# A change to a kernel

A Trainium2 kernel in raw Bass. Each change is traced through the code before it is run; then its result is given, and at the end why.

## The inputs

From the reference program:

~~~python
kernel_name = 'mk_conv_preact_d2_conv_nchw256_75f7cd'
~~~

The reference program's inputs, by name, type and shape:

~~~text
x: float32 [4, 256, 64, 64]
L0_conv_Wq: float32 [32, 256]
L0_conv_bq: float32 [32]
L0_conv_Wk: float32 [32, 256]
L0_conv_bk: float32 [32]
L0_conv_Wv: float32 [256, 256]
L0_conv_bv: float32 [256]
L0_conv_gamma: float32 [1]
L1_conv_w1: float32 [32, 256]
L1_conv_b1: float32 [32]
L1_conv_g1: float32 [32]
L1_conv_be1: float32 [32]
L1_conv_m1: float32 [32]
L1_conv_v1: float32 [32]
L1_conv_w2: float32 [256, 528]
L1_conv_b2: float32 [256]
L1_conv_g2: float32 [256]
L1_conv_be2: float32 [256]
L1_conv_m2: float32 [256]
L1_conv_v2: float32 [256]
~~~

## The kernel

This version passes the check below. Parts that the changes do not touch are left out, as marked.

~~~python
from contextlib import ExitStack
import concourse.bass as bass
from concourse import mybir
B, C, HW = 4, 256, 4096
CK = C // 8
MID = 32
PAIRS = MID * (MID + 1) // 2
P = 128
CH = 512
NCH = HW // CH
NT = HW // P
QT = CH // P
H2 = C // P
GROUP = 8
REM = PAIRS - 4 * P
W2C = 4 * P + 96
GN_EPS = 1e-5
BN_EPS = 1e-5
GN_MAX = 182.0
TINY = 1e-30
F16_TOP = 2.0 ** 15
QK_TOP = 2.0 ** 14
M_ROWS = (2.0 ** 14, 2.0 ** 3)
LO = 2.0 ** 11
EXP_SHIFT = 8.0
SLOTS = 4
LEAD = 5
V_BQ, V_BK, V_BV, V_GAMMA, V_B1, V_G1, V_BE1, V_M1, V_V1 = 0, 1, 2, 4, 5, 6, 7, 8, 9
V_B2, V_G2, V_BE2, V_M2, V_V2, V_FROW, V_N = 10, 12, 14, 16, 18, 20, 21
def build(nc, x, wq, wk, wv, w1, w2, vec, ident, gmean, sel, out):
    f32, f16 = mybir.dt.float32, mybir.dt.float16
    ACT = mybir.ActivationFunctionType
    ALU = mybir.AluOpType
    AX = mybir.AxisListType.X
    ds = bass.ds
    ctx = ExitStack()
    with ctx:
        def sb(name, shape, dt):
            return ctx.enter_context(nc.sbuf_tensor(name, shape, dt))
        def sem(name):
            return ctx.enter_context(nc.semaphore(name))
        xa = sb("xa", [P, H2, HW], f32)
        xs = sb("xs", [P, H2, HW], f32)
        xh = sb("xh", [P, H2, HW], f16)
        xl = sb("xl", [P, H2, HW], f16)
        fst = sb("fst", [P, HW], f16)
        gst = sb("gst", [P, HW], f16)
        xn = sb("xn", [P, 2, H2, CH], f32)
        hth = sb("hth", [P, NT, C + 1], f16)
        htl = sb("htl", [P, NT, C], f16)
# ... lines 51 to 67 left out
        gve = [sb(f"gve{i}", [P, H2], f32) for i in range(2)]
        rstd = [sb(f"rstd{i}", [P, H2], f32) for i in range(2)]
        nbias = [sb(f"nbias{i}", [P, H2], f32) for i in range(2)]
        ht32 = htl[:].rearrange("p t c -> p (t c)").bitcast(f32)
        ht16 = htl[:].rearrange("p t c -> p (t c)")
# ... lines 73 to 98 left out
        exps = sb("exps", [P, 4], f32)
        carrier = sb("carrier", [P, 1], f32)
        spare = sb("spare", [P, 16], f32)
        bq = sb("bq", [96, 1], f32)
# ... lines 103 to 105 left out
        gbv = sb("gbv", [P, H2], f32)
        s1a = sb("s1a", [P, 1], f32)
        t1a = sb("t1a", [P, 1], f32)
        sc2 = sb("sc2", [P, H2], f32)
        t2 = sb("t2", [P, H2], f32)
        acc = [ctx.enter_context(nc.psum_tensor(f"acc{i}", [P, CH], f32)) for i in range(QT)]
        sps = [ctx.enter_context(nc.psum_tensor(f"sps{i}", [P, CH], f32)) for i in range(2)]
        tps = [ctx.enter_context(nc.psum_tensor(f"tps{i}", [P, CH], f32)) for i in range(2)]
# ... lines 114 to 117 left out
        set_dve = sem("set_dve")
        set_pool = sem("set_pool")
        set_pe = sem("set_pe")
        set_act = sem("set_act")
# ... lines 122 to 125 left out
        gn_pow = sem("gn_pow")
        gn_ok = sem("gn_ok")
        xh_ok = sem("xh_ok")
        xn_act, xn_dve = sem("xn_act"), sem("xn_dve")
        xl_ok = sem("xl_ok")
        f_mm, g_mm, h_mm = sem("f_mm"), sem("g_mm"), sem("h_mm")
        f_hi, g_hi, h_hi = sem("f_hi"), sem("g_hi"), sem("h_hi")
# ... lines 133 to 158 left out
            def __init__(self, eng, s, base=0):
                self.eng, self.s, self.base, self.n = eng, s, base, 0
            def __call__(self, ins):
                ins.then_inc(self.s, 1)
                self.n += 1
                self.eng.wait_ge(self.s, self.base + self.n)
        AHEAD = 3
        LAST_PIECES = [(t, NCH - 1) for t in range(QT)] + [(QT, NCH - 2), (QT, NCH - 1)]
        FIRST_LAST = (NCH - 1) * LEAD - 1
        NORM_AT = NCH - 4
        SPLITS = NT - QT + 1
        NLOADS = 9
        GN_STEPS = 6
        M_STEPS = 4
        xv = x.rearrange("b (h p) n -> b p h n", p=P)
        ov = out.rearrange("b (h p) n -> b p h n", p=P)
        R_BANK = [acc[1], acc[2], acc[3], tps[0], tps[1]]
        Y_BANK = acc[0]
        Z_BANK = sps
        (K_NQ, K_NK, K_PR, K_SUM, K_C2, K_A, K_BB, K_T, K_RS1, K_INV1, K_T1, K_YB, K_A2, K_AA, K_IA) = range(15)
        K_RV, K_RW, K_INV2, K_MX, K_U, K_W = 16, 18, 20, 22, 24, 26
        mark = {}
        def h_bank(c, k):
            return acc[2 * (c % 2) + k]
        @block.sync
        def _(sp):
# ... lines 185 to 187 left out
            for c in range(NCH):
                sp.dma_start(xa[:, :, c * CH:(c + 1) * CH], xv[0, :, :, c * CH:(c + 1) * CH]).then_inc(x_in[c], 16)
            def store(b, c):
                sp.wait_ge(res_ok, b * NCH + c + 1)
                sp.dma_start(ov[ds(b, 1), :, :, c * CH:(c + 1) * CH].rearrange("a p h n -> (a p) h n"),
                             og[:, c % 2]).then_inc(og_free[c % 2], 16)
            with sp.Fori(0, B - 1) as b:
                for c in range(NCH):
                    sp.wait_ge(x1_ok, 2 * (b * NCH + c + 1))
                    sp.dma_start(xa[:, :, c * CH:(c + 1) * CH],
                                 xv[ds(b + 1, 1), :, :, c * CH:(c + 1) * CH].rearrange("a p h n -> (a p) h n")
                                 ).then_inc(x_next, 16)
# ... lines 200 to 208 left out
        def _(dve):
            V = nc.vector
            s = Steps(dve, set_dve)
            def col(k, n=1, p=P):
                return sc[0:p, k:k + n]
            def vc(k, n=1, p=P):
                return vs[0:p, k:k + n]
            carried = [0]
            def carry_wait():
                carried[0] = (carried[0] + 1) % 16
                V.memset(spare[:, carried[0]:carried[0] + 1], 0.0)
            counted = [0]
            def first_stats():
                c, h = divmod(counted[0], H2)
                counted[0] += 1
                if h == 0:
                    dve.wait_ge(x_in[c], 16)
                ins = V.bn_stats(bst[0][:, h, c], xa[:, h, c * CH:(c + 1) * CH])
                if counted[0] == H2 * NCH:
                    ins.then_inc(st_ok, 1)
            def s2(ins):
                ins.then_inc(set_dve, 1)
                s.n += 1
                if counted[0] < H2 * NCH:
                    first_stats()
                dve.wait_ge(set_dve, s.n)
            def magnitude(o, v, least, step=s):
                step(V.scalar_tensor_tensor(o, v, -1.0, v, ALU.mult, ALU.max))
                step(V.tensor_scalar(o, o, least, None, ALU.add))
            s(V.memset(gst[96:P, :], 0.0))
            mark["zeros"] = s.n
            dve.wait_ge(w_in, 16 * NLOADS)
            dve.wait_ge(set_pool, 1)
            s(V.tensor_scalar(col(K_W), vc(V_V1), BN_EPS, None, ALU.add))
            s(V.tensor_scalar(col(K_W + 1, 2), vc(V_V2, 2), BN_EPS, None, ALU.add))
            mark["variances"] = s.n
            s(V.tensor_copy(idh[:], idn[:]))
            s(V.tensor_reduce(col(K_NQ, 1, 96), wqn[:], AX, ALU.add, apply_absolute_value=True))
            s(V.tensor_reduce(col(K_NK, 1, 96), wkn[:], AX, ALU.add, apply_absolute_value=True))
            magnitude(col(K_U, 2, 96), vc(V_BQ, 2, 96), TINY)
            s(V.tensor_tensor(col(K_NQ, 2, 96), col(K_NQ, 2, 96), col(K_U, 2, 96), ALU.add))
            s(V.tensor_tensor(col(K_PR, 1, 96), col(K_NQ, 1, 96), col(K_NK, 1, 96), ALU.mult))
            mark["bounds"] = s.n
            dve.wait_ge(set_pe, 1)
            s(V.tensor_scalar(esc[:], tps[1][:, 0:1], GN_MAX ** 2 / QK_TOP ** 2, None, ALU.mult))
            s(V.reciprocal(col(K_C2), esc[:]))
            s(V.reciprocal(col(K_BB, 1, 96), col(K_NQ, 1, 96)))
            s(V.scalar_tensor_tensor(col(K_T, 1, 96), col(K_NK, 1, 96), col(K_C2, 1, 96), col(K_BB, 1, 96),
                                     ALU.mult, ALU.mult))
            mark["ratio"] = s.n
            dve.wait_ge(set_pool, 3)
            s(V.reciprocal(col(K_T, 1, 96), col(K_A, 1, 96)))
            s(V.tensor_tensor(col(K_BB, 1, 96), col(K_T, 1, 96), col(K_C2, 1, 96), ALU.mult))
            s(V.tensor_scalar(wqn[:], wqn[:], col(K_A, 1, 96), None, ALU.mult))
            s(V.tensor_scalar(wkn[:], wkn[:], col(K_BB, 1, 96), None, ALU.mult))
            s(V.tensor_tensor(bq[:], vc(V_BQ, 1, 96), col(K_A, 1, 96), ALU.mult))
            s(V.tensor_tensor(bk[:], vc(V_BK, 1, 96), col(K_BB, 1, 96), ALU.mult))
            def moments(n, layer):
                g = Steps(dve, gn_dve, n * GN_STEPS)
                dve.wait_ge(st_ok, n + 1)
                carry_wait()
                for h in range(H2):
                    last = V.bn_aggr(bag[layer][:, h], bst[layer][:, h].rearrange("p c k -> p (c k)"))
                g(last)
                g(V.tensor_tensor(gmq[layer][:], bag[layer][:, :, 0], bag[layer][:, :, 0], ALU.mult))
                g(V.tensor_copy(gin[layer][:, :, 0], bag[layer][:, :, 0]))
                V.tensor_tensor(gin[layer][:, :, 1], bag[layer][:, :, 1], gmq[layer][:], ALU.add).then_inc(gn_in, 1)
            s(V.tensor_reduce(col(K_RV, 2), wvn, AX, ALU.add, apply_absolute_value=True))
            s(V.tensor_scalar(col(K_RV, 2), col(K_RV, 2), TINY, GN_MAX / F16_TOP, ALU.add, ALU.mult))
            s(V.reciprocal(col(K_RW, 2), col(K_RV, 2)))
            for h in range(H2):
                s(V.tensor_scalar(wvn[:, h], wvn[:, h], col(K_RW + h), None, ALU.mult))
            s(V.tensor_scalar(vout[:], col(K_RV, 2), vc(V_GAMMA), None, ALU.mult))
            s(V.tensor_scalar(gbv[:], vc(V_BV, 2), vc(V_GAMMA), None, ALU.mult))
            s(V.tensor_scalar(mw[:, 4], mw[:, 0], 0.0, col(K_C2), ALU.mult, ALU.add))
            s(V.tensor_scalar(mw[:, 4], mw[:, 4], EXP_SHIFT, None, ALU.mult))
            mark["scaled_qkv"] = s.n
            s2(V.tensor_reduce(col(K_MX, 2), w2n, AX, ALU.max, apply_absolute_value=True))
            s2(V.tensor_scalar(col(K_MX, 2), col(K_MX, 2), TINY, 2.0 ** -14, ALU.add, ALU.mult))
            s2(V.reciprocal(col(K_U, 2), col(K_MX, 2)))
            for h in range(H2):
                s2(V.tensor_scalar(w2n[:, h], w2n[:, h], col(K_U + h), None, ALU.mult))
            s2(V.tensor_reduce(col(K_RS1), w1n[:], AX, ALU.add, apply_absolute_value=True))
            s2(V.tensor_tensor(col(K_INV1), vc(V_G1), col(K_W), ALU.mult))
            s2(V.tensor_tensor(col(K_YB), col(K_RS1), col(K_INV1), ALU.mult))
            s2(V.tensor_scalar(col(K_RS1), col(K_RS1), TINY, 2.0 ** -7, ALU.add, ALU.mult))
            s2(V.reciprocal(col(K_U), col(K_RS1)))
            s2(V.tensor_scalar(w1n[:], w1n[:], col(K_U), None, ALU.mult))
            mark["scaled"] = s.n
            s2(V.tensor_tensor(col(K_T1), vc(V_B1), vc(V_M1), ALU.subtract))
            s2(V.scalar_tensor_tensor(col(K_T1), col(K_T1), col(K_INV1), vc(V_BE1), ALU.mult, ALU.add))
            magnitude(col(K_T), col(K_YB), 0.0, s2)
            s2(V.tensor_scalar(col(K_YB), col(K_T), GN_MAX, None, ALU.mult))
            magnitude(col(K_U), col(K_T1), 1e-15, s2)
            s2(V.tensor_tensor(col(K_YB), col(K_YB), col(K_U), ALU.add))
            s2(V.tensor_tensor(col(K_YB), col(K_YB), col(K_YB), ALU.mult))
            mark["squares"] = s.n
            dve.wait_ge(set_act, 1)
            V.tensor_tensor(wqT[:, 1], acc[0][:, 0:192].rearrange("p (h c) -> p h c", h=2), wqT[:, 0], ALU.subtract)
            V.tensor_tensor(wkT[:, 1], acc[1][:, 0:192].rearrange("p (h c) -> p h c", h=2), wkT[:, 0], ALU.subtract)
            s2(V.tensor_tensor(wvT[:, 1], acc[2][:].rearrange("p (h c) -> p h c", h=2), wvT[:, 0], ALU.subtract))
            mark["weights_qkv"] = s.n
            dve.wait_ge(set_pe, 4)
            s2(V.tensor_scalar(col(K_T), tps[1][:, 8:9], 1.0 / F16_TOP, None, ALU.mult))
            s2(V.reciprocal(col(K_A2), col(K_T)))
            mark["square"] = s.n
            s2(V.tensor_tensor(col(K_INV2, 2), vc(V_G2, 2), col(K_W + 1, 2), ALU.mult))
            s2(V.tensor_tensor(t2[:], vc(V_B2, 2), vc(V_M2, 2), ALU.subtract))
            s2(V.tensor_tensor(t2[:], t2[:], col(K_INV2, 2), ALU.mult))
            s2(V.tensor_tensor(t2[:], t2[:], vc(V_BE2, 2), ALU.add))
            s2(V.tensor_tensor(col(K_INV2, 2), col(K_INV2, 2), col(K_MX, 2), ALU.mult))
            while counted[0] < H2 * NCH:
                first_stats()
            moments(0, 0)
            dve.wait_ge(set_pool, 4)
            s2(V.tensor_tensor(col(K_T), col(K_AA), col(K_AA), ALU.mult))
            s2(V.reciprocal(col(K_IA), col(K_T)))
            s2(V.tensor_scalar(sc2[:], col(K_INV2, 2), col(K_IA), None, ALU.mult))
            s2(V.tensor_scalar(col(K_AA), col(K_AA), LO, None, ALU.mult))
            s2(V.tensor_tensor(col(K_T), col(K_INV1), col(K_RS1), ALU.mult))
            s2(V.tensor_tensor(s1a[:], col(K_T), col(K_AA), ALU.mult))
            s2(V.tensor_tensor(t1a[:], col(K_T1), col(K_AA), ALU.mult))
            def variance(n, layer):
                g = Steps(dve, gn_dve, n * GN_STEPS + 3)
                gs, gq, gv = gsb[layer], gmq[layer], gve[layer]
                dve.wait_ge(gn_pe, n + 1)
                g(V.tensor_copy(gs[:].rearrange("p h k -> p (h k)"), Y_BANK[:, 0:4]))
                g(V.tensor_tensor(gq[:], gs[:, :, 0], gs[:, :, 0], ALU.mult))
                g(V.tensor_tensor(gv[:], gs[:, :, 1], gq[:], ALU.subtract))
                V.tensor_scalar(gv[:], gv[:], 0.0, GN_EPS, ALU.max, ALU.add).then_inc(gn_var, 1)
            def bias(n, layer):
                dve.wait_ge(gn_pow, n + 1)
                V.scalar_tensor_tensor(nbias[layer][:], gsb[layer][:, :, 0], -1.0, rstd[layer][:], ALU.mult,
                                       ALU.mult).then_inc(gn_ok, 1)
            def normed(b, c):
                at = slice(c * CH, (c + 1) * CH)
                dve.wait_ge(xl_ok, (b * 2 + 1) * NCH + c + 1)
                for h in range(H2 if c < AHEAD else 1):
                    last = V.tensor_scalar(xn[:, c % 2, h], xs[:, h, at], rstd[1][:, h:h + 1], nbias[1][:, h:h + 1],
                                           ALU.mult, ALU.add)
                last.then_inc(xn_dve, 1)
            def query_low(n, c):
                at = slice(c * CH, (c + 1) * CH)
                dve.wait_ge(f_hi, n + 1)
                V.scalar_tensor_tensor(fst[64:96, at], sps[0][64:96, :], bq[64:96], fst[64:96, at],
                                       ALU.add, ALU.subtract).then_inc(f_lo, 1)
            def key_low(n, c):
                at = slice(c * CH, (c + 1) * CH)
                dve.wait_ge(g_hi, n + 1)
                V.scalar_tensor_tensor(gst[32:64, at], sps[1][32:64, :], bk[32:64], gst[32:64, at],
                                       ALU.add, ALU.subtract).then_inc(g_lo, 1)
            def value_low(n, c, k):
                dve.wait_ge(h_hi, 2 * n + k + 1)
                t = c * QT + 2 * k
                V.tensor_tensor(htl[:, t:t + 2], h_bank(c, k)[:].rearrange("p (t c) -> p t c", t=2),
                                hth[:, t:t + 2, 0:C], ALU.subtract).then_inc(h_lo, 1)
            def piece_max(n, tile, c, par):
                dve.wait_ge(t_mm, n + 1)
                V.reduce_max(mx[:, ds(tile, 1), c], tps[par][:], AX).then_inc(t_free, 1)
            def tile_max(n, tile, k):
                dve.wait_ge(t_free, n + 2)
                carry_wait()
                V.tensor_reduce(nm[:, k:k + 1], mx[:, ds(tile, 1)], AX, ALU.max, negate=True).then_inc(nm_ok, 1)
            def finish_block(n, J, half_):
                dve.wait_ge(o_mm, 2 * n + half_ + 1)
                at = ds(J * CH, CH)
                V.scalar_tensor_tensor(xs[:, half_, at], tps[1 - half_][:], vout[:, half_:half_ + 1],
                                       xa[:, half_, at], ALU.mult, ALU.add).then_inc(x1_ok, 1)
            def stats(n, J, half_):
                dve.wait_ge(x1_ok, 2 * n + half_ + 1)
                return V.bn_stats(bst[1][:, half_, ds(J, 1)].rearrange("p a k -> p (a k)"), xs[:, half_, ds(J * CH, CH)])
            def next_stats(b, c, h):
                dve.wait_ge(x_next, 16 * (b * NCH + c + 1))
                return V.bn_stats(bst[0][:, h, ds(c, 1)].rearrange("p a k -> p (a k)"), xa[:, h, ds(c * CH, CH)])
            def divide(b, J):
                n = b * NCH + J
                for j in range(QT):
                    if j + 1 < QT:
                        dve.wait_ge(acc_mm, n * (QT - 1) + j + 1)
                    else:
                        dve.wait_ge(p_free, SLOTS + (n + 1) * NT)
                    V.reciprocal(rinv[:, j:j + 1], acc[j][:, C:C + 1]).then_inc(rinv_ok, 1)
                for j in (2, 3):
                    dve.wait_ge(rinv_ok, n * QT + j + 1)
                    V.tensor_scalar(ot[:, j], acc[j][:, 0:C], rinv[:, j:j + 1], None, ALU.mult).then_inc(ot_dve, 1)
            def group(b, J, q, maxima=True, pending=True, finish=False, closing=False):
                k = J * QT + q
                T = b * (NT * NCH) + J * NT + q * 8
                N = b * (NT * NCH) + (k + LEAD) * 8
                for u in range(8):
                    dve.wait_ge(p32_ok, T + u + 1)
                    V.tensor_tensor(pl[:, u % SLOTS], p32[:, u % SLOTS], ph[:, u % SLOTS],
                                    ALU.subtract).then_inc(pl_ok, 1)
                    if closing and u == 7:
                        divide(b, J)
                    if u == 0 and pending:
                        piece_max(N - 1, k + LEAD - 1, 7, 1)
                        tile_max(N, k + LEAD - 1, (q + LEAD - 1) % QT)
                    if finish and u in (1, 2):
                        if u == 1:
                            dve.wait_ge(bv_ok, b + 1)
                        finish_block(b * NCH + J - 1, J - 1, u - 1)
                    if finish and u in (2, 3):
                        stats(b * NCH + J - 1, J - 1, u - 2)
                    if finish and u in (6, 7):
                        next_stats(b, J - 1, u - 6)
                    if maxima and u:
                        piece_max(N + u - 1, k + LEAD, u - 1, (u - 1) % 2)
            def products(n, g, par):
                rows = P if g < 4 else 96
                dve.wait_ge(sel_mm, 5 * n + g + 1)
                dve.wait_ge(y_ok, n + 1)
                V.tensor_tensor(pb[0:rows, g], ybig[0:rows, par], R_BANK[g][0:rows, :],
                                ALU.mult).then_inc(pb_ok, 1)
            def product_low(n, g):
                dve.wait_ge(qh_ok, 5 * n + g + 1)
                if g < 4:
                    V.scalar_tensor_tensor(ql[g], qh[g], -LO, pb[:, g], ALU.mult,
                                           ALU.add).then_inc(ql_ok, 1)
                else:
                    V.scalar_tensor_tensor(qh[g][64:96, :], qh[g][64:96, :], -LO, pb[64:96, g], ALU.mult,
                                           ALU.add).then_inc(ql_ok, 1)
            def y_low(n, par):
                dve.wait_ge(yh_ok, n + 1)
                V.scalar_tensor_tensor(yst[32:64, par], yst[32:64, par], -LO, ybig[32:64, par], ALU.mult,
                                       ALU.add).then_inc(yl_ok, 1)
            variance(0, 0)
            dve.wait_ge(set_act, 2)
            V.tensor_tensor(w1T[:, 1], acc[3][:, 0:256].rearrange("p (h c) -> p h c", h=2), w1T[:, 0], ALU.subtract)
            V.tensor_tensor(w2T[:, 1, 0:2], sps[0][:].rearrange("p (g c) -> p g c", g=2), w2T[:, 0, 0:2], ALU.subtract)
            V.tensor_tensor(w2T[:, 1, 2:4], sps[1][:].rearrange("p (g c) -> p g c", g=2), w2T[:, 0, 2:4], ALU.subtract)
            s(V.tensor_tensor(w2r[32:64, :], tps[0][32:64, 0:C], w2r[32:64, :], ALU.subtract))
            mark["weights"] = s.n
            bias(0, 0)
            with dve.Fori(0, B) as b:
                for c in range(NCH):
                    n = b * NCH + c
                    def early(t, c=c):
                        if c and t < LEAD:
                            i = (c - 1) * LEAD + t
                            piece_max(b * (NT * NCH) + i, t, c - 1, i % 2)
                    early(0)
                    query_low(n, c)
                    early(1)
                    key_low(n, c)
                    if c < NCH - 1:
                        value_low(n, c, 0)
                    early(2)
                    if c < NCH - 1:
                        value_low(n, c, 1)
                    early(3)
                    if c < NCH - 1:
                        early(4)
                for i, (t, c) in enumerate(LAST_PIECES):
                    i += FIRST_LAST
                    piece_max(b * (NT * NCH) + i, t, c, i % 2)
                    if (t, c) == (QT - 1, NCH - 1):
                        dve.wait_ge(t_free, b * (NT * NCH) + i + 1 + 2)
# ... lines 467 to 471 left out
                    dve.wait_ge(m_rows, b * NT + t - QT + 1)
                    tile_max(b * (NT * NCH) + NCH * LEAD, t, t % QT)
                group(b, 0, 0, pending=False)
                with dve.Fori(0, NCH - 2) as J:
                    for q in (1, 2, 3):
                        group(b, J, q, closing=(q == 3))
                    group(b, J + 1, 0, finish=True)
                for q in (1, 2, 3):
                    group(b, NCH - 2, q, maxima=(q < 3), closing=(q == 3))
                group(b, NCH - 1, 0, maxima=False, pending=False, finish=True)
                for q in (1, 2, 3):
                    group(b, NCH - 1, q, maxima=False, pending=False, closing=(q == 3))
                for h in range(H2):
                    finish_block(b * NCH + NCH - 1, NCH - 1, h)
                for h in range(H2):
                    last = stats(b * NCH + NCH - 1, NCH - 1, h)
                last.then_inc(st_ok, 1)
                moments(b * 2 + 1, 1)
                variance(b * 2 + 1, 1)
                bias(b * 2 + 1, 1)
                dve.wait_ge(gn_ok, b * 2 + 2)
                normed(b, 0)
                dve.wait_ge(xn_dve, b * NCH + 1)
                dve.wait_ge(xh_ok, b * (2 * NCH) + NCH + 1)
                for h in range(H2):
                    last = V.tensor_tensor(xl[:, h, 0:CH], xn[:, 0, h], xh[:, h, 0:CH], ALU.subtract)
                last.then_inc(xl_ok, 1)
                for c in range(1, AHEAD):
                    normed(b, c)
                y_low(b * NCH, 0)
                products(b * NCH, 0, 0)
                products(b * NCH, 1, 0)
                for c in range(NCH):
                    n = b * NCH + c
                    more = c + 1 < NCH
                    product_low(n, 0)
                    products(n, 2, c % 2)
                    product_low(n, 1)
                    products(n, 3, c % 2)
                    if more:
                        y_low(n + 1, (c + 1) % 2)
                    product_low(n, 2)
                    products(n, 4, c % 2)
                    if c == NORM_AT + 1:
                        bias(b * 2 + 2, 0)
                    product_low(n, 3)
                    if more:
                        products(n + 1, 0, (c + 1) % 2)
                    product_low(n, 4)
                    if more:
                        products(n + 1, 1, (c + 1) % 2)
                    if c + AHEAD < NCH:
                        normed(b, c + AHEAD)
                    if c == 0:
                        for h in range(H2):
                            last = next_stats(b, NCH - 1, h)
                        last.then_inc(st_ok, 1)
                    if c == 1:
                        moments(b * 2 + 2, 0)
                    if c == NORM_AT:
                        variance(b * 2 + 2, 0)
        @block.gpsimd
        def _(pool):
            nc.gpsimd.memset(exps[:, 0:3], -0.5).then_inc(xl_ok, 2)
            nc.gpsimd.memset(exps[:, 3:4], 0.5).then_inc(t_free, 2)
            nc.gpsimd.memset(mrow[:, 0:1], 0.0).then_inc(p_free, SLOTS)
            nc.gpsimd.memset(mrow[:, 1:2], 0.0).then_inc(ot_act, 2)
            nc.gpsimd.memset(ones[:, 0:P // 4], 1.0).then_inc(ot_dve, 2)
            nc.gpsimd.memset(mrow[:, 2:QT], 0.0).then_inc(m_ok, QT)
            nc.gpsimd.memset(hth[:, :, C:C + 1], 1.0).then_inc(og_free[0], 16)
            nc.gpsimd.memset(ones[:, P // 4:P // 2], 1.0).then_inc(og_free[1], 16)
            for i in range(2):
                nc.gpsimd.memset(mw[:, i], M_ROWS[i])
                nc.gpsimd.memset(mw[:, 2 + i], 1 / M_ROWS[i])
            nc.gpsimd.memset(ones[:, P // 2:], 1.0).then_inc(set_pool, 1)
            pool.wait_ge(set_pool, 1)
            pool.wait_ge(set_dve, mark["variances"])
            nc.gpsimd.tensor_tensor(sc[:, K_W:K_W + 3], sc[:, K_W:K_W + 3], exps[:, 0:3],
                                    ALU.pow).then_inc(set_pool, 1)
            pool.wait_ge(set_dve, mark["ratio"])
            nc.gpsimd.tensor_tensor(sc[0:96, K_A:K_A + 1], sc[0:96, K_T:K_T + 1], exps[0:96, 3:4],
                                    ALU.pow).then_inc(set_pool, 1)
            pool.wait_ge(set_dve, mark["square"])
            nc.gpsimd.tensor_tensor(sc[:, K_AA:K_AA + 1], sc[:, K_A2:K_A2 + 1], exps[:, 3:4],
                                    ALU.pow).then_inc(set_pool, 1)
            def power(n, layer):
                pool.wait_ge(gn_var, n)
                nc.gpsimd.tensor_tensor(rstd[layer][:], gve[layer][:], exps[:, 0:2], ALU.pow).then_inc(gn_pow, 1)
            def low(b, layer, c):
                at = slice(c * CH, (c + 1) * CH)
                pool.wait_ge(xh_ok, (b * 2 + layer) * NCH + c + 1)
                pool.wait_ge(xn_dve if layer else xn_act, b * NCH + c + 1)
                for h in range(H2):
                    last = nc.gpsimd.tensor_tensor(xl[:, h, at], xn[:, c % 2, h], xh[:, h, at], ALU.subtract)
                last.then_inc(xl_ok, 1)
            def split_max(n, k, splits):
                pool.wait_ge(nm_ok, n + 1)
                pool.wait_ge(m_ok, n + 1)
                wide = k.stop - k.start
                step = Steps(pool, m_pool, splits * M_STEPS)
                tt = nc.gpsimd.tensor_tensor
                def wt(i):
                    return mw[:, i, 0:wide]
                step(tt(r3[:, k], nm[:, k], wt(4), ALU.add))
                step(tt(mrow[:, k, 96], r3[:, k], wt(2), ALU.mult))
                step(tt(r2[:, k], mrow[:, k, 96], wt(0), ALU.mult))
                step(tt(r1[:, k], r3[:, k], r2[:, k], ALU.subtract))
                tt(mrow[:, k, 97], r1[:, k], wt(3), ALU.mult).then_inc(m_rows, wide)
            def residual(b, c):
                pool.wait_ge(z_ok, 2 * (b * NCH + c + 1))
                pool.wait_ge(og_free[c % 2], 16 * (b * (NCH // 2) + c // 2 + 1))
                for h in range(H2):
                    last = nc.gpsimd.tensor_tensor(og[:, c % 2, h], xs[:, h, c * CH:(c + 1) * CH],
                                                   zt[:, c % 2, h], ALU.add)
                last.then_inc(res_ok, 1)
            power(1, 0)
            for c in range(AHEAD):
                low(0, 0, c)
            with pool.Fori(0, B) as b:
                for c in range(AHEAD, NCH):
                    low(b, 0, c)
                pool.wait_ge(xh_ok, b * (2 * NCH) + NCH)
                pool.wait_ge(xn_act, b * NCH + NCH)
                nc.gpsimd.tensor_tensor(carrier[:], exps[:, 0:1], exps[:, 0:1], ALU.mult)
                for h in range(H2):
                    last = nc.gpsimd.tensor_scalar(xa[:, h], xa[:, h], 1.0, gbv[:, h:h + 1], ALU.mult, ALU.add)
                last.then_inc(bv_ok, 1)
                split_max(b * NT + QT - 1, slice(0, QT), b * SPLITS)
                with pool.Fori(1, NT // QT) as jj:
                    for u in range(QT):
                        split_max(b * NT + jj * QT + u, slice(u, u + 1), b * SPLITS + 1 - QT + jj * QT + u)
                power(b * 2 + 2, 1)
                pool.wait_ge(xl_ok, b * (2 * NCH) + NCH + 3)
                for c in range(1, AHEAD):
                    low(b, 1, c)
                for c in range(NCH):
                    if c + AHEAD < NCH:
                        low(b, 1, c + AHEAD)
                    if c == NORM_AT:
                        power(b * 2 + 3, 0)
# ... lines 612 to 618 left out
        def _(act):
            A = nc.scalar.activation
            act.wait_ge(set_pool, 1)
            act.wait_ge(set_dve, mark["zeros"])
            act.wait_ge(w_in, 16 * NLOADS)
# ... lines 624 to 633 left out
            act.wait_ge(set_act, 2)
            A(w2T[:, 2], w2T[:, 0], ACT.Copy, scale=1.0 / LO)
            A(w2r[64:96, :], w2r[64:96, :], ACT.Copy, scale=1.0 / LO).then_inc(set_act, 1)
            def high(b, layer, c, h):
                last = A(xh[:, h, c * CH:(c + 1) * CH], (xs if layer else xa)[:, h, c * CH:(c + 1) * CH],
                         ACT.Identity, bias=nbias[layer][:, h:h + 1], scale=rstd[layer][:, h:h + 1])
                if h == H2 - 1:
                    last.then_inc(xh_ok, 1)
            def normed(b, c, h):
                if h == 0:
                    act.wait_ge(xl_ok, b * (2 * NCH) + c + 1)
                last = A(xn[:, c % 2, h], xa[:, h, c * CH:(c + 1) * CH], ACT.Identity,
                         bias=nbias[0][:, h:h + 1], scale=rstd[0][:, h:h + 1])
                if h == H2 - 1:
                    last.then_inc(xn_act, 1)
            def norm(b, c):
                for h in range(H2):
                    high(b, 0, c, h)
                for h in range(H2):
                    normed(b, c, h)
            def project_high(n, c):
                at = slice(c * CH, (c + 1) * CH)
                act.wait_ge(f_mm, n + 1)
                A(fst[0:96, at], sps[0][0:96, :], ACT.Identity, bias=bq[:]).then_inc(f_hi, 1)
                act.wait_ge(g_mm, n + 1)
                A(gst[0:96, at], sps[1][0:96, :], ACT.Identity, bias=bk[:]).then_inc(g_hi, 1)
                for k in range(2):
                    act.wait_ge(h_mm, 2 * n + k + 1)
                    t = c * QT + 2 * k
                    A(hth[:, t:t + 2, 0:C], h_bank(c, k)[:].rearrange("p (t c) -> p t c", t=2),
                      ACT.Copy).then_inc(h_hi, 1)
            def divide(b, J):
                for j in (0, 1):
                    act.wait_ge(rinv_ok, (b * NCH + J) * QT + j + 1)
                    A(ot[:, j], acc[j][:, 0:C], ACT.Copy, scale=rinv[:, j:j + 1]).then_inc(ot_act, 1)
            def group(b, J, q, rows=True, finish=False):
                k = J * QT + q
                T = b * (NT * NCH) + J * NT + q * 8
                for u in range(8):
                    act.wait_ge(s_mm, T + u + 1)
                    act.wait_ge(p_free, T + u + 1)
                    A(ph[:, u % SLOTS], sps[u % 2][:], ACT.Exp, scale=esc[:]).then_inc(ph_ok, 1)
                    A(p32[:, u % SLOTS], sps[u % 2][:], ACT.Exp, scale=esc[:]).then_inc(p32_ok, 1)
                    if finish and u == 1:
                        divide(b, J - 1)
                    if rows and u == 4:
                        act.wait_ge(m_mm, b * NT + k + LEAD)
                        A(gst[96:98, ds((k + LEAD - 1) * P, P)], tps[0][96:98, 0:P], ACT.Copy).then_inc(m_ok, 1)
            def y_out(n, par):
                act.wait_ge(y_mm, n + 1)
                A(ybig[:, par], Y_BANK[:], ACT.Relu, bias=t1a[:], scale=s1a[:]).then_inc(y_ok, 1)
            def y_high(n, par):
                act.wait_ge(y_ok, n + 1)
                A(yst[:, par], ybig[0:64, par], ACT.Copy, scale=1.0 / LO).then_inc(yh_ok, 1)
            def z_out(n, c):
                for h in range(H2):
                    act.wait_ge(z_mm, 2 * n + h + 1)
                    if c >= 2:
                        act.wait_ge(res_ok, n - 1)
                    A(zt[:, c % 2, h], Z_BANK[h][:], ACT.Relu, bias=t2[:, h:h + 1],
                      scale=sc2[:, h:h + 1]).then_inc(z_ok, 1)
            def product_high(n, g):
                rows = P if g < 4 else 96
                act.wait_ge(pb_ok, 5 * n + g + 1)
                A(qh[g][0:rows, :], pb[0:rows, g], ACT.Copy, scale=1.0 / LO).then_inc(qh_ok, 1)
            act.wait_ge(gn_ok, 1)
            for c in range(AHEAD):
                norm(0, c)
            with act.Fori(0, B) as b:
                for c in range(NCH):
                    if c + AHEAD < NCH:
                        norm(b, c + AHEAD)
                    project_high(b * NCH + c, c)
                act.wait_ge(m_mm, b * NT + QT)
                A(gst[96:98, 0:CH], tps[0][96:98, :], ACT.Copy).then_inc(m_ok, QT)
                group(b, 0, 0)
                with act.Fori(0, NCH - 2) as J:
                    for q in (1, 2, 3):
                        group(b, J, q)
                    group(b, J + 1, 0, finish=True)
                for q in (1, 2, 3):
                    group(b, NCH - 2, q)
                group(b, NCH - 1, 0, rows=False, finish=True)
                for q in (1, 2, 3):
                    group(b, NCH - 1, q, rows=False)
                divide(b, NCH - 1)
                act.wait_ge(gn_ok, 2 * b + 2)
                for c in range(AHEAD - 1):
                    for h in range(H2):
                        high(b, 1, c, h)
                y_out(b * NCH, 0)
                y_high(b * NCH, 0)
                for h in range(H2):
                    high(b, 1, AHEAD - 1, h)
                product_high(b * NCH, 0)
                for c in range(NCH):
# ... lines 730 to 738 left out
                    product_high(n, 2)
                    if c + AHEAD < NCH:
                        act.wait_ge(xl_ok, (b * 2 + 1) * NCH + c + AHEAD + 1)
                        A(xn[:, (c + AHEAD) % 2, 1], xs[:, 1, (c + AHEAD) * CH:(c + AHEAD + 1) * CH], ACT.Identity,
                          bias=nbias[1][:, 1:2], scale=rstd[1][:, 1:2])
                        high(b, 1, c + AHEAD, 0)
                    if c == NORM_AT + 1:
                        act.wait_ge(gn_ok, 2 * b + 3)
                        high(b + 1, 0, 0, 0)
                        high(b + 1, 0, 0, 1)
                    if c == NORM_AT + 2:
                        high(b + 1, 0, 1, 0)
                        high(b + 1, 0, 1, 1)
                    product_high(n, 3)
                    if c + AHEAD < NCH:
                        high(b, 1, c + AHEAD, 1)
                    if c in (NORM_AT + 1, NORM_AT + 2):
                        normed(b + 1, c - NORM_AT - 1, 0)
                        normed(b + 1, c - NORM_AT - 1, 1)
                    product_high(n, 4)
                    if more:
                        product_high(n + 1, 0)
                z_out(b * NCH + NCH - 1, NCH - 1)
                norm(b + 1, 2)
        @block.tensor
        def _(pe):
            mm = nc.tensor.matmul
            pe.wait_ge(w_in, 16 * NLOADS)
            pe.wait_ge(set_pool, 1)
            pe.wait_ge(set_dve, mark["bounds"])
            mm(tps[1][:, 0:1], ones[0:CK, :], sc[0:CK, K_PR:K_PR + 1], start=True, stop=True).then_inc(set_pe, 1)
# ... lines 770 to 790 left out
            def three(out, wT, at, cols):
                for i in range(H2):
                    for w, v in ((0, xh), (0, xl), (1, xh)):
                        last = mm(out, wT[:, w, i, cols], v[:, i, at], start=(i == 0 and w == 0 and v is xh),
                                  stop=(i == H2 - 1 and w == 1))
                return last
            def moments(n, layer):
                pe.wait_ge(gn_in, n + 1)
                mm(Y_BANK[:, 0:4], gm[:], gin[layer][:].rearrange("p h k -> p (h k)"), start=True,
                   stop=True).then_inc(gn_pe, 1)
            def queries(b, c):
                n = b * NCH + c
                pe.wait_ge(xl_ok, b * (2 * NCH) + c + 3)
                if c:
                    pe.wait_ge(f_lo, n)
                three(sps[0][0:96, :], wqT, slice(c * CH, (c + 1) * CH), slice(0, 96)).then_inc(f_mm, 1)
            def keys(b, c):
                n = b * NCH + c
                if c:
                    pe.wait_ge(g_lo, n)
                three(sps[1][0:96, :], wkT, slice(c * CH, (c + 1) * CH), slice(0, 96)).then_inc(g_mm, 1)
            def values(b, c, k):
                n = b * NCH + c
                if c >= 2:
                    pe.wait_ge(h_lo, 2 * (n - 2) + k + 1)
                for e in range(2):
                    t = (c * QT + 2 * k + e) * P
                    for i in range(H2):
                        for w, v in ((0, xh), (1, xh), (0, xl)):
                            last = mm(h_bank(c, k)[:, e * C:(e + 1) * C], v[:, i, t:t + P], wvT[:, w, i],
                                      start=(i == 0 and w == 0 and v is xh), stop=(i == H2 - 1 and v is xl))
                last.then_inc(h_mm, 1)
            def piece(n, tile, c, par):
                pe.wait_ge(t_free, n + 1)
                mm(tps[par][:], gst[0:96, ds(tile * P, P)], fst[0:96, c * CH:(c + 1) * CH], start=True,
                   stop=True).then_inc(t_mm, 1)
            def scores(T, tile, J, par, first=False):
                if not first:
                    pe.wait_ge(p32_ok, T - 1)
                mm(sps[par][:], fst[:, tile * P:(tile + 1) * P], gst[:, ds(J * CH, CH)], start=True,
                   stop=True).then_inc(s_mm, 1)
            def transposed(n, h):
                pe.wait_ge(ot_act, 2 * (n + 2))
                pe.wait_ge(ot_dve, 2 * (n + 2))
                for j in range(QT):
                    last = tr(tps[1 - h][:, j * P:(j + 1) * P], ot[:, j, h * P:(h + 1) * P], idn[:])
                last.then_inc(o_mm, 1)
            def group(b, J, q, maxima=True, rows=True, finish=False, end=False):
                k = J * QT + q
                T = b * (NT * NCH) + J * NT + q * 8
                N = b * (NT * NCH) + (k + LEAD) * 8
                for u in range(8):
                    t = q * 8 + u
                    if t + 2 < NT:
                        scores(T + u + 2, t + 2, J, u % 2)
                    elif not end:
                        if t + 2 == NT:
                            pe.wait_ge(m_ok, b * NT + (J + 2) * QT + QT)
                        scores(T + u + 2, t + 2 - NT, J + 1, u % 2)
                    if rows and u == 4:
                        tile = k + LEAD - 1
                        if maxima:
                            pe.wait_ge(t_free, N + u + 1)
                        pe.wait_ge(m_rows, b * NT + tile + 1)
                        mm(tps[0][:, 0:P], mrow[:, (q + LEAD - 1) % QT], idh[:], start=True,
                           stop=True).then_inc(m_mm, 1)
                    if finish and u in (1, 2):
                        n = b * NCH + J - 1
                        if maxima:
                            pe.wait_ge(t_free, N + u + 1)
                        transposed(n, u - 1)
                    slot = u % SLOTS
                    pe.wait_ge(ph_ok, T + u + 1)
                    for j in range(QT):
                        if t == 0:
                            pe.wait_ge(ot_act if j < 2 else ot_dve, (b * NCH + J) * 2 + j % 2 + 1)
                        w = ph[:, slot, j * P:(j + 1) * P]
                        mm(acc[j][:, 0:C + 1], w, hth[:, t], start=(t == 0), stop=False)
                        mm(acc[j][:, 0:C], w, htl[:, t], start=False, stop=False)
                    if rows and u == 4:
                        pe.wait_ge(m_ok, b * NT + tile + 1 + QT)
                    if finish and u in (1, 2):
                        pe.wait_ge(x1_ok, 2 * n + u)
                    if maxima:
                        piece(N + u, k + LEAD, u, u % 2)
                    pe.wait_ge(pl_ok, T + u + 1)
                    for j in range(QT):
                        last = mm(acc[j][:, 0:C + 1], pl[:, slot, j * P:(j + 1) * P], hth[:, t], start=False,
                                  stop=(t == NT - 1))
                        if t == NT - 1 and j + 1 < QT:
                            last.then_inc(acc_mm, 1)
                    last.then_inc(p_free, 1)
            def project_y(b, c):
                n = b * NCH + c
                pe.wait_ge(xl_ok, b * (2 * NCH) + NCH + c + 3)
                pe.wait_ge(y_ok, n)
                three(Y_BANK[:], w1T, slice(c * CH, (c + 1) * CH), slice(0, P)).then_inc(y_mm, 1)
            def project_first_y(b):
                pe.wait_ge(xh_ok, b * (2 * NCH) + NCH + 1)
                for i in range(H2):
                    for w in range(2):
                        mm(Y_BANK[:], w1T[:, w, i], xh[:, i, 0:CH], start=(i == 0 and w == 0), stop=False)
                pe.wait_ge(xl_ok, b * (2 * NCH) + NCH + 3)
                mm(Y_BANK[:], w1T[:, 0, 0], xl[:, 0, 0:CH], start=False, stop=False)
                mm(Y_BANK[:], w1T[:, 0, 1], xl[:, 1, 0:CH], start=False, stop=True).then_inc(y_mm, 1)
            def select(par, g):
                cols = slice(g * P, min((g + 1) * P, W2C))
                rows = P if g < 4 else 96
                mm(R_BANK[g][0:rows, :], selh[:, cols], yst[:, par], start=True, stop=True).then_inc(sel_mm, 1)
# ... lines 900 to 904 left out
                    def early(t, c=c):
                        if c and t < LEAD:
                            if t == 0:
                                pe.wait_ge(f_lo, b * NCH + c)
                                pe.wait_ge(g_lo, b * NCH + c)
                            if t == QT and c == 1:
                                pe.wait_ge(g_lo, b * NCH + 2)
                            i = (c - 1) * LEAD + t
                            piece(b * (NT * NCH) + i, t, c - 1, i % 2)
# ... lines 914 to 1001 left out
def kernel(x, L0_conv_Wq, L0_conv_bq, L0_conv_Wk, L0_conv_bk, L0_conv_Wv, L0_conv_bv, L0_conv_gamma,
# ... lines 1003 to 1009 left out
    def column(i, c):
        lo, hi = sorted((c, (c + i) % MID))
        return base[hi - lo] + lo
# ... lines 1013 to 1017 left out
    for i in range(MID // 2):
        for c in range(MID):
            sel[(c + i) % MID, i * MID + c] = 1
            sel[MID + (c + i) % MID, i * MID + c] = 1 / LO
    for r in range(3):
        at = 4 * P + r * 32
        w2p[:, at:at + REM] = np.asarray(L1_conv_w2)[:, rest]
        for c in range(REM):
            sel[(c + MID // 2) % MID, at + c] = 1
            sel[MID + (c + MID // 2) % MID, at + c] = 1 / LO
    vec = np.zeros((P, V_N), f)
    for k, v in ((V_BQ, L0_conv_bq), (V_BK, L0_conv_bk)):
        vec[:96, k] = np.tile(np.asarray(v), 3)
    vec[:, V_GAMMA] = np.asarray(L0_conv_gamma)[0]
    for k, v in ((V_B1, L1_conv_b1), (V_G1, L1_conv_g1), (V_BE1, L1_conv_be1), (V_M1, L1_conv_m1),
                 (V_V1, L1_conv_v1)):
        vec[:, k] = np.tile(np.asarray(v), 4)
# ... lines 1035 to 1038 left out
    arrays = {
        "x": np.ascontiguousarray(np.asarray(x).reshape(B, C, HW)),
        "wq": np.tile(np.asarray(L0_conv_Wq), (3, 1)),
        "wk": np.tile(np.asarray(L0_conv_Wk), (3, 1)),
        "wv": np.ascontiguousarray(np.asarray(L0_conv_Wv).reshape(H2, P, C).transpose(1, 0, 2)),
        "w1": np.tile(np.asarray(L1_conv_w1), (4, 1)),
# ... lines 1045 to 1051 left out
    args = [nc.dram_tensor(k, a.shape, mybir.dt.from_np(a.dtype), kind="ExternalInput").ap()
            for k, a in arrays.items()]
    args.append(nc.dram_tensor("out", (B, C, HW), mybir.dt.float32, kind="ExternalOutput").ap())
# ... lines 1055 to 1058 left out
~~~

## The check

Each version is built for the chip and then run in the instruction-level simulator with its race detector on. The run must end, and the outputs must be finite and agree with the reference within bounds. A version can fail by a data race, a semaphore race, a deadlock, NaN or inf, wrong values, a read of memory that it has not written, or a refusal by the build. The simulator fills memory that was never written with NaN and refuses most reads of bytes that still belong to an earlier tile.

## Change 1, to the kernel above

~~~diff
--- before.py
+++ after.py
@@ -320,14 +320,6 @@
             while counted[0] < H2 * NCH:
                 first_stats()
             moments(0, 0)
-            dve.wait_ge(set_pool, 4)
-            s2(V.tensor_tensor(col(K_T), col(K_AA), col(K_AA), ALU.mult))
-            s2(V.reciprocal(col(K_IA), col(K_T)))
-            s2(V.tensor_scalar(sc2[:], col(K_INV2, 2), col(K_IA), None, ALU.mult))
-            s2(V.tensor_scalar(col(K_AA), col(K_AA), LO, None, ALU.mult))
-            s2(V.tensor_tensor(col(K_T), col(K_INV1), col(K_RS1), ALU.mult))
-            s2(V.tensor_tensor(s1a[:], col(K_T), col(K_AA), ALU.mult))
-            s2(V.tensor_tensor(t1a[:], col(K_T1), col(K_AA), ALU.mult))
             def variance(n, layer):
                 g = Steps(dve, gn_dve, n * GN_STEPS + 3)
                 gs, gq, gv = gsb[layer], gmq[layer], gve[layer]
@@ -347,6 +339,11 @@
                     last = V.tensor_scalar(xn[:, c % 2, h], xs[:, h, at], rstd[1][:, h:h + 1], nbias[1][:, h:h + 1],
                                            ALU.mult, ALU.add)
                 last.then_inc(xn_dve, 1)
+            def first_low(b, layer):
+                dve.wait_ge(xh_ok, b * (2 * NCH) + layer * NCH + 1)
+                for h in range(H2):
+                    last = V.tensor_tensor(xl[:, h, 0:CH], xn[:, 0, h], xh[:, h, 0:CH], ALU.subtract)
+                last.then_inc(xl_ok, 1)
             def query_low(n, c):
                 at = slice(c * CH, (c + 1) * CH)
                 dve.wait_ge(f_hi, n + 1)
@@ -440,6 +437,21 @@
             s(V.tensor_tensor(w2r[32:64, :], tps[0][32:64, 0:C], w2r[32:64, :], ALU.subtract))
             mark["weights"] = s.n
             bias(0, 0)
+            dve.wait_ge(gn_ok, 1)
+            for h in range(H2):
+                last = V.tensor_scalar(xn[:, 0, h], xa[:, h, 0:CH], rstd[0][:, h:h + 1], nbias[0][:, h:h + 1],
+                                       ALU.mult, ALU.add)
+            last.then_inc(xn_act, 1)
+            dve.wait_ge(xn_act, 1)
+            first_low(0, 0)
+            dve.wait_ge(set_pool, 4)
+            s(V.tensor_tensor(col(K_T), col(K_AA), col(K_AA), ALU.mult))
+            s(V.reciprocal(col(K_IA), col(K_T)))
+            s(V.tensor_scalar(sc2[:], col(K_INV2, 2), col(K_IA), None, ALU.mult))
+            s(V.tensor_scalar(col(K_AA), col(K_AA), LO, None, ALU.mult))
+            s(V.tensor_tensor(col(K_T), col(K_INV1), col(K_RS1), ALU.mult))
+            s(V.tensor_tensor(s1a[:], col(K_T), col(K_AA), ALU.mult))
+            s(V.tensor_tensor(t1a[:], col(K_T1), col(K_AA), ALU.mult))
             with dve.Fori(0, B) as b:
                 for c in range(NCH):
                     n = b * NCH + c
@@ -492,10 +504,7 @@
                 dve.wait_ge(gn_ok, b * 2 + 2)
                 normed(b, 0)
                 dve.wait_ge(xn_dve, b * NCH + 1)
-                dve.wait_ge(xh_ok, b * (2 * NCH) + NCH + 1)
-                for h in range(H2):
-                    last = V.tensor_tensor(xl[:, h, 0:CH], xn[:, 0, h], xh[:, h, 0:CH], ALU.subtract)
-                last.then_inc(xl_ok, 1)
+                first_low(b, 1)
                 for c in range(1, AHEAD):
                     normed(b, c)
                 y_low(b * NCH, 0)
@@ -585,7 +594,8 @@
                                                    zt[:, c % 2, h], ALU.add)
                 last.then_inc(res_ok, 1)
             power(1, 0)
-            for c in range(AHEAD):
+            pool.wait_ge(xl_ok, 3)
+            for c in range(1, AHEAD):
                 low(0, 0, c)
             with pool.Fori(0, B) as b:
                 for c in range(AHEAD, NCH):
@@ -657,6 +667,7 @@
                 A(fst[0:96, at], sps[0][0:96, :], ACT.Identity, bias=bq[:]).then_inc(f_hi, 1)
                 act.wait_ge(g_mm, n + 1)
                 A(gst[0:96, at], sps[1][0:96, :], ACT.Identity, bias=bk[:]).then_inc(g_hi, 1)
+            def value_high(n, c):
                 for k in range(2):
                     act.wait_ge(h_mm, 2 * n + k + 1)
                     t = c * QT + 2 * k
@@ -697,13 +708,20 @@
                 act.wait_ge(pb_ok, 5 * n + g + 1)
                 A(qh[g][0:rows, :], pb[0:rows, g], ACT.Copy, scale=1.0 / LO).then_inc(qh_ok, 1)
             act.wait_ge(gn_ok, 1)
-            for c in range(AHEAD):
+            for h in range(H2):
+                high(0, 0, 0, h)
+            for c in range(1, AHEAD):
                 norm(0, c)
             with act.Fori(0, B) as b:
                 for c in range(NCH):
+                    project_high(b * NCH + c, c)
                     if c + AHEAD < NCH:
-                        norm(b, c + AHEAD)
-                    project_high(b * NCH + c, c)
+                        for h in range(H2):
+                            high(b, 0, c + AHEAD, h)
+                    value_high(b * NCH + c, c)
+                    if c + AHEAD < NCH:
+                        for h in range(H2):
+                            normed(b, c + AHEAD, h)
                 act.wait_ge(m_mm, b * NT + QT)
                 A(gst[96:98, 0:CH], tps[0][96:98, :], ACT.Copy).then_inc(m_ok, QT)
                 group(b, 0, 0)
~~~

### Trace

**1. The diff, hunk by hunk.**
- DVE setup: the seven steps that make `sc2`, `s1a`, `t1a` leave their place after `moments(0, 0)`, with `dve.wait_ge(set_pool, 4)`.
- DVE: new helper `first_low(b, layer)` waits on `xh_ok`, reads `xn[:, 0]` and `xh`, writes `xl[:, :, 0:CH]`, increments `xl_ok`.
- DVE after `bias(0, 0)`: new writes of `xn[:, 0, h]` with an increment of `xn_act`, a wait `xn_act >= 1`, `first_low(0, 0)`, then the seven steps through `s`.
- DVE batch loop: the inline layer 1 low part becomes `first_low(b, 1)`.
- Pool: new `wait_ge(xl_ok, 3)`; the prologue runs c = 1, 2 only.
- ACT: `project_high` is split, giving `value_high`.
- ACT: prologue c = 0 does only `high`. The loop order is now `project_high`, `high`, `value_high`, `normed`.

**2. The moved scale steps.** `s2` and `s` share `s.n` and `set_dve`. `counted[0]` has already reached 16 there, so `s2` would add no statistics. Each step still waits for its own increment. `K_AA` comes from Pool, whose wait is `mark["square"]`, set before the move, and Pool performs that pow before `power(1, 0)`. No cycle arises: `variance(0, 0)` needs `gn_pe`, not these columns. `moments`, `variance` and `bias` touch no `sc` column. The reader is ACT in `y_out` and `z_out`. It first waits `gn_ok >= 2*b + 2`, raised by DVE's `bias(1, 1)`, which follows all seven waited steps. Every read is therefore ordered. `mark["weights"]` shrinks by seven; its users are in left-out lines, but the mark is still taken after the last low weight.

**3. Operands of the new DVE block.** `xa[:, h, 0:CH]` was awaited by `dve.wait_ge(x_in[c], 16)` at c = 0. `rstd[0]` is ordered by `gn_pow >= 1` in `bias`, and `nbias[0]` by `dve.wait_ge(gn_ok, 1)`. The operands are SBUF fp32 with `[P, 1]` scalars, the form already used in `normed`. `xh` chunk 0 is ordered by `xh_ok >= 1`, since 0*16 + 0*8 + 1 = 1. For layer 1 the helper gives b*16 + 8 + 1, the value of the removed line.

**4. Counts of `xl_ok`.** Pool's memset gives 2 and `first_low(0, 0)` gives 3. Pool then waits for 3 and adds 4 and 5 for c = 1, 2. PE's `queries(0, 0)` wants 3, and c = 1 wants 4. ACT's `normed(0, 2)` waits 0 + 2 + 1 = 3, the release of slot 0 by DVE. Pool's new wait keeps its increments behind DVE's, and Pool's earlier memset precedes `power(1, 0)` and hence `gn_ok`. The count is determinate.

**5. Counts of `xn_act`.** Before the change ACT alone incremented it. Now there are two sources at the start:
- DVE: `last.then_inc(xn_act, 1)` after writing `xn[:, 0]`.
- ACT: `normed(0, 1, 1)`, reached from `for c in range(1, AHEAD): norm(0, c)`.

Can ACT's first increment arrive before DVE's? ACT passes `gn_ok >= 1`, the same event that releases DVE. It runs `high` for chunk 0 and chunk 1, then `normed(0, 1, 0)` waits `xl_ok >= 0 + 1 + 1 = 2`. Pool's opening memset already supplied 2. `norm` is printed whole and contains no other wait. Nothing in ACT's path depends on DVE's `xn[:, 0]` write or on `first_low`.

Thus ACT's increment is unordered with DVE's increment and with DVE's `dve.wait_ge(xn_act, 1)`. Either engine's increment can meet that wait.

**6. What rests on the wait.** `first_low` reads `xn[:, 0, h]`, just written by DVE. The Trainium skill, "VectorE: DVE Perf Modes", says that DRAIN does not make a same-engine read-after-write safe, and that a semaphore or one intervening DVE op removed the stale reads. If ACT's increment meets `xn_act >= 1`, the wait does not prove that the write finished. The following `xh_ok >= 1` comes from ACT and proves nothing about DVE's write of `xn[:, 0]`. On likely timing DVE needs two operations, while ACT needs six before its increment, so DVE probably arrives first. Then the values are right in that run, yet the ambiguity remains independently of timing.

**7. Does Pool share the ambiguity?** `low(0, 0, 1)` waits `xn_act >= 2`. By then `xl_ok >= 3` has passed. ACT's `normed(0, 2)` also needs `xl_ok >= 3`, so a third increment needs DVE's `first_low` first. The sum 2 means DVE's one and ACT's chunk 1, since DVE's increment is complete before its `xl_ok`. The value is right.

**8. ACT's new loop order.** For c = 0: `project_high` needs `f_mm` and `g_mm`, which need `xl` chunk 0. Then `high(0, 0, 3)`, `value_high(0)`, and `normed(0, 3)`, waiting `xl_ok >= 4`, which is Pool's chunk 1. PE's values for c = 0 need no `normed(3)`. Middle trip c = 4: `normed(b, 7)` waits b*16 + 8, i.e. chunk 5 lowered, prepared two trips earlier. Last trips c = 5..7 have no norm. Part of PE's loop is left out, but `values(b, c, k)` waits only `h_lo` from two chunks back. No cycle shows. The total of `xn_act` over batch 0 is 1 + 7 = 8, as Pool's later waits expect.

**9. Weighing.** The moved scales, the `xl_ok` hand-over and the ACT reordering close. The remaining fault is `xn_act >= 1` on DVE, which the DVE increment and ACT's chunk 1 increment can both meet. It is present on every schedule as an ambiguity of the semaphore. The data race on `xn[:, 0]` appears only if ACT wins, and a deadlock is not indicated. The forecast is a report of a semaphore race on `xn_act`.

Verdict before the run: it fails with a semaphore race (chance of passing: 7 in 100).

### Result

The version failed with a semaphore race.

~~~text
SemaphoreRace: DVE (I-429) waits for semaphore $122 xn_act >= 1, which can be met by DVE (I-427) (incremented it to 1) and also by Activation (I-2614) (incremented it to 2): on hardware the wait may pass after either.
~~~

## Trying a fix

Step 5 found this fault: I-427 is the DVE increment after `xn[:, 0]`, I-429 the wait `xn_act >= 1`, and I-2614 the chunk 1 increment of ACT. The repair has to order the ACT increment after that wait; `xl_ok >= 3`, raised by `first_low(0, 0)`, does so.

~~~diff
--- before.py
+++ after.py
@@ -711,6 +711,10 @@
             for h in range(H2):
                 high(0, 0, 0, h)
-            for c in range(1, AHEAD):
-                norm(0, c)
+            for h in range(H2):
+                high(0, 0, 1, h)
+            act.wait_ge(xl_ok, 3)
+            for h in range(H2):
+                normed(0, 1, h)
+            norm(0, 2)
             with act.Fori(0, B) as b:
                 for c in range(NCH):
~~~

The third `xl_ok` increment can only be DVE's, since Pool waits for 3 before adding more. DVE issues it after `xn_act >= 1`, so ACT's chunk 1 increment follows that wait. `first_low` needs only `xh_ok >= 1`, which ACT raises before the new wait, so no cycle arises. The total of `xn_act` stays 8 per batch. The remaining risk is a second fault in the ACT loop order against left-out PE lines. Chance of passing: 86 in 100.

The patched version passed the check.

The run confirms that the added wait removes the report and that the moved scale steps and the split ACT loop pass with it; the patched version was not run on a chip. The patch cures the fault: in every schedule `xl_ok` at 3 places ACT's first `xn_act` increment behind DVE's wait. It gives up the overlap of DVE's chunk 0 block with ACT's `normed(0, 1, h)` and with the `high` operations of chunk 2 that follow it. The change otherwise stands.

## Why change 1 failed

The message reports that the wait can be met by DVE's increment and also by ACT's. An increment that the wait does not count is safe when it is ordered after that wait, or after the increments that the wait counted; ACT's was ordered after neither. The try says that the repair has to order it after the wait, but ordering it after DVE's increment I-427 would also have served.

Before the change ACT alone incremented `xn_act`, and DVE never waited on it. Pool did the low part of chunk 0 for layer 0, in `low(0, 0, 0)`.

Chip harm is unclear. The Trainium skill, "VectorE: DVE Perf Modes", also reports that one intervening DVE op removed the stale reads, and each half's write and read have one op between them here.

The trace in hindsight. The forecast was right, and step 5 decided it. The recounts of `xl_ok` (3, then 4 and 5), `xn_act` (1 + 7 = 8) and ACT's six operations hold. Step 6 cites the intervening-operation exception without applying it: the h = 1 write stands between write and read of h = 0, and the h = 0 subtraction between those of h = 1. Step 7's sum of 2 holds with or without the patch, because Pool waits for `xl_ok >= 3` first and DVE's `xn_act` increment is complete before its `xl_ok`. Step 2 on `mark["weights"]` and step 8 on PE's loop lean partly on left-out lines. The patched version passes with the moved scales and the ACT loop inside `Fori` as the change wrote them.

To carry over. When a change gives an engine a self-wait on a semaphore that another engine also increments, check that each of the other engine's increments that the wait does not count is ordered after the wait, or after the increments that the wait counts.
